# A change to a kernel

A Trainium2 kernel in raw Bass. Each change is traced through the code before it is run; then its result is given, and at the end why.

## The inputs

From the reference program:

~~~python
kernel_name = 'mk_gnn_resnorm_d2_gnn_r8_87b8c1'
~~~

The reference program's inputs, by name, type and shape:

~~~text
x: float32 [6250, 128]
src: int32 [206250]
dst: int32 [206250]
edge_type_5: int32 [206250]
edge_type_8: int32 [206250]
edge_weight1: float32 [206250, 1]
L0_gnn_W_in: float32 [8, 128, 128]
L0_gnn_W_hid: float32 [8, 128, 128]
L0_gnn_W_out: float32 [8, 128, 128]
L1_gnn_weight: float32 [5, 128, 128]
L1_gnn_gate_weight: float32 [5, 128]
L1_gnn_gate_bias: float32 [5, 1]
L1_gnn_bias: float32 [128]
~~~

## The kernel

This version passes the check below. Parts that the changes do not touch are left out, as marked.

~~~python
import concourse.bass as bass
from concourse import mybir
from contextlib import ExitStack
f32 = mybir.dt.float32
i32 = mybir.dt.int32
ALU = mybir.AluOpType
ACT = mybir.ActivationFunctionType
AX = mybir.AxisListType
P = 128
N_NODES = 6250
N_EDGES = 206250
D = 128
R0, R1 = 8, 5
SLOTS_PER_NODE = 8
LAYERS = 4
GATED = 3
TW = 13
HALVES = 2
TI = TW * HALVES
GROUP = TW * P
ITERS = -(-N_EDGES // (TI * P))
GROUPS = ITERS * HALVES
WIN = 64
BLOCK = 100
BLOCKS = -(-N_NODES // BLOCK)
NPAD = BLOCKS * BLOCK
LAST_ROWS = N_NODES - (BLOCKS - 1) * BLOCK
LAG = 2
MAIN_BLOCKS = ITERS - LAG
CHUNK = 1664
NCHUNK = 4
CW = CHUNK // 4
# ... lines 33 to 48 stand in the diff
    with ExitStack() as ctx:
        def sb(name, shape, dt=f32):
            return ctx.enter_context(nc.sbuf_tensor(name, shape, dt))
        def ps(name, shape, dt=f32):
            return ctx.enter_context(nc.psum_tensor(name, shape, dt))
        def sem(name):
            return ctx.enter_context(nc.semaphore(name))
        sums = sb("sums", [P, SUMS])
        residual = sb("residual", [P, NPAD])
        src_i = sb("src_i", [P, GROUPS, TW], i32)
        dst_i = sb("dst_i", [P, GROUPS, TW], i32)
        type_i = [sb(f"type{r}_i", [P, GROUPS, TW], i32) for r in (R0, R1)]
        row_of = [sb(f"row_of_{r}", [P, GROUPS, TW]) for r in (R0, R1)]
        weight_of = [sb("edge_weight", [P, GROUPS, TW]), sb("one_weight", [P, GROUPS, TW])]
        dst_of = sb("dst_of", [P, GROUPS, 2, TW])
        base_row = sb("base_row", [1, GROUPS], i32)
        base_all = sb("base_all", [P, GROUPS], i32)
        base_least = sb("base_least", [P, ITERS, HALVES], i32)
        base_f = sb("base_f", [P, GROUPS])
        base_least_f = sb("base_least_f", [P, GROUPS])
        src_row = sb("src_row", [P, GROUPS, TW])
        base_over = sb("base_over", [P, GROUPS])
# ... lines 71 to 75 left out
        iota_i = sb("iota_i", [P, CHUNK], i32)
        iota_f = sb("iota_f", [P, CHUNK])
        ident = sb("ident", [P, P])
        rows_now = [sb(f"rows_now{v}", [P, TW], i32) for v in range(HALVES)]
        weight_now = [sb(f"weight_now{v}", [P, TW]) for v in range(HALVES)]
        dst_now = [sb(f"dst_now{v}", [P, 2, TW]) for v in range(HALVES)]
        gathered = sb("gathered", [P, TI, D])
        onehot = [sb(f"onehot{v}", [P, TW, WIN]) for v in range(HALVES)]
        dst_shift = sb("dst_shift", [P, NCHUNK, TW])
        wide_onehot = sb("wide_onehot", [P, CHUNK])
        weights = [sb(f"weights{i}", [P, SLOTS_PER_NODE * D]) for i in range(3)]
        weights.append(sb("weights3", [P, GCOLS]))
# ... lines 88 to 95 stand in the diff
        stats = sb("stats", [BLOCK, 6])
        mean_var = sb("mean_var", [BLOCK, 2])
        std = sb("std", [BLOCK, 1])
# ... lines 99 to 105 stand in the diff
        x_turns = [turned, window[0]]
# ... lines 107 to 120 stand in the diff
        rows_stored = [sem(f"rows_stored{i}") for i in range(2)]
        check_step = sem("check_step")
        check_summed = sem("check_summed")
        iota_placed = sem("iota_placed")
        rows_staged = [sem(f"rows_staged{v}") for v in range(HALVES)]
        edges_staged = sem("edges_staged")
# ... lines 127 to 130 left out
        windows_added = sem("windows_added")
# ... lines 132 to 140 left out
        norm_turned = sem("norm_turned")
        logits_ready = sem("logits_ready")
        gates_ready = sem("gates_ready")
        out_stored = [sem(f"out_stored{i}") for i in range(2)]
        shifted = sem("shifted")
# ... lines 146 to 155 stand in the diff
            if buf == 0:
                within = b if not isinstance(b, int) or b < MAIN_BLOCKS else MAIN_BLOCKS + TAIL_BUF[:b - MAIN_BLOCKS].count(0)
                return USES0_FIRST + USES0_LAYER * layer + within
            return USES1_FIRST + USES1_LAYER * layer + TAIL_BUF[:b - MAIN_BLOCKS].count(1)
        def out_uses(b, buf):
            if buf == 0:
                return b if not isinstance(b, int) or b < MAIN_BLOCKS else MAIN_BLOCKS + TAIL_BUF[:b - MAIN_BLOCKS].count(0)
# ... lines 163 to 193 stand in the diff
            load_x(0, 0)
# ... lines 195 to 225 stand in the diff
                for b, buf in zip(TAIL, TAIL_BUF):
                    store_rows(layer, b, buf)
            with sp.Fori(0, MAIN_BLOCKS) as b:
                store_out(b, 0)
            for b, buf in zip(TAIL, TAIL_BUF):
                store_out(b, buf, LAST_ROWS if b == BLOCKS - 1 else BLOCK)
            sp.wait_ge(out_stored[0], 16 * USES0_LAYER)
            sp.wait_ge(out_stored[1], 16 * USES1_LAYER)
# ... lines 234 to 272 stand in the diff
                with pool.Fori(0, ITERS) as t:
                    for v in range(HALVES):
                        pool.wait_ge(rows_staged[v], t + (layer * ITERS + 1))
                        pool.sem_inc(windows_begun, 1)
                        for j in range(TW):
                            nc.gpsimd.indirect_dma_start(
                                gathered[:, v * TW + j, :], None, tables[layer % 2],
                                bass.IndirectOffsetOnAxis(ap=rows_now[v][:, j:j + 1], axis=0)
# ... lines 281 to 318 stand in the diff
                    if layer == GATED:
                        act.wait_ge(windows_added, added)
                        act.wait_ge(y_ready, m)
                        nc.scalar.activation(relu_t[:, :], sums[:, nodes(b)], ACT.Relu,
                                             bias=bias_col[:, 0:1]).then_inc(relu_ready, 1)
                    act.wait_ge(variance_ready, m + 1)
                    nc.scalar.activation(std[:, :], mean_var[:, 1:2], ACT.Sqrt,
# ... lines 326 to 361 stand in the diff
            nc.vector.tensor_reduce(checks[:, 0:1], inside, AX.XY, ALU.max).then_inc(check_step, 1)
            nc.vector.tensor_reduce(checks[:, 1:2], inside, AX.XY, ALU.min).then_inc(check_step, 1)
            nc.vector.tensor_reduce(checks[:, 2:3], base_over[:, :], AX.X, ALU.min).then_inc(check_step, 1)
            dve.wait_ge(check_step, 4)
            nc.vector.tensor_scalar(checks[:, 3:4], checks[:, 0:1], float(WIN), None, ALU.is_ge).then_inc(check_step, 1)
            nc.vector.tensor_scalar(checks[:, 4:6], checks[:, 1:3], 0.0, None, ALU.is_lt).then_inc(check_step, 1)
            dve.wait_ge(check_step, 6)
            nc.vector.tensor_reduce(bad_edges[:, :], checks[:, 3:6], AX.X, ALU.add).then_inc(check_step, 1)
            dve.wait_ge(check_summed, 1)
# ... lines 371 to 385 stand in the diff
                    dve.wait_ge(relu_ready, m - BLOCKS + 1)
                    nc.vector.tensor_tensor(y_t[buf][:, :], relu_t[:, :], residual[:, nodes(b)], ALU.add
                                            ).then_inc(y_ready, 1)
                else:
                    nc.vector.tensor_tensor(y_t[buf][:, :], sums[:, nodes(b)], residual[:, nodes(b)], ALU.add
                                            ).then_inc(y_ready, 1)
            def layernorm(layer, b, buf):
                m = norm_number(layer, b)
                dve.wait_ge(y_turned, m + 1)
                nc.vector.bn_stats(stats[:, :], turned[0:BLOCK, 0:D])
                dve.drain()
                nc.vector.bn_aggr(mean_var[:, :], stats[:, :]).then_inc(variance_ready, 1)
                dve.wait_ge(std_ready, m + 1)
                nc.vector.reciprocal(rstd[:, :], std[:, :]).then_inc(rstd_ready, 1)
                dve.wait_ge(rstd_ready, m + 1)
                if layer == GATED and not (isinstance(b, int) and out_uses(b, buf) == 0):
                    dve.wait_ge(out_stored[buf], 16 * out_uses(b, buf))
                nc.vector.tensor_scalar(norm[buf][:, :], turned[0:BLOCK, 0:D], mean_var[:, 0:1], rstd[:, 0:1],
                                        ALU.subtract, ALU.mult).then_inc(norm_ready, 1)
            def gate_logits(layer, b, buf):
                m, n = norm_number(layer, b), block_number(layer, b)
# ... lines 407 to 413 stand in the diff
                    layernorm(layer, b, buf)
                if layer == 2:
# ... lines 416 to 422 stand in the diff
                dve.wait_ge(sums_cleared, layer + 1)
            def sorted_layer(layer):
                k0 = layer * GROUPS
                def onehots(k, v):
                    dve.wait_ge(edges_staged, k + 1)
                    for j in range(TW):
                        last = nc.vector.tensor_scalar(onehot[v][:, j, :], iota_ps[:, 0:WIN], dst_now[v][:, 0, j:j + 1],
                                                       weight_now[v][:, j:j + 1], ALU.is_equal, ALU.mult)
                    last.then_inc(onehots_ready, 1)
                def add_window(t, k, v):
                    start = dve.value_load(base_row[0:1, bass.ds(t * HALVES + v, 1)], min_val=0, max_val=N_NODES - 1)
                    dve.wait_ge(tiles_summed, (k - k0) * TW + (layer * ITERS * TI + TW))
# ... lines 435 to 440 stand in the diff
                    if b is not None and layer >= 2:
                        if layer == 2:
                            dve.wait_ge(windows_added, k + 2)
                        read_y(layer, b, 0)
                    add_window(t, k, 0)
                    if not last:
# ... lines 447 to 460 stand in the diff
                    iteration(t, None)
                iteration(LAG, 0)
                with dve.Fori(LAG + 1, ITERS - 1) as t:
                    iteration(t, t - LAG)
# ... lines 465 to 480 stand in the diff
                                                           None, ALU.add)
                        last.then_inc(shifted, 1)
                        dve.wait_ge(shifted, t * HALVES + (k0 + v + 1))
                        for j in range(TW):
                            for q in range(NCHUNK):
                                m = t * (TI * NCHUNK) + ((n0 + v * TW + j) * NCHUNK + q)
                                nc.vector.tensor_scalar(wide_onehot[:, :], iota_f[:, :], dst_shift[:, q, j:j + 1],
                                                        weight_now[v][:, j:j + 1], ALU.is_equal, ALU.mult
                                                        ).then_inc(wide_ready, 1)
# ... lines 490 to 495 stand in the diff
                    tail_block(layer, 0, 0)
                    with dve.Fori(1, MAIN_BLOCKS) as b:
                        tail_block(layer, b, 0)
                for b, buf in zip(TAIL, TAIL_BUF):
# ... lines 500 to 502 left out
                for layer in range(LAYERS):
                    sorted_layer(layer)
            with dve.Else():
                for layer in range(LAYERS):
# ... lines 507 to 541 stand in the diff
            def turn_y(layer, b, buf):
                m = norm_number(layer, b)
                pe.wait_ge(y_ready, m + 1)
                nc.tensor.transpose(turned[0:BLOCK, 0:D], y_t[buf][:, :], ident[:, :]).then_inc(y_turned, 1)
            def turn_norm(layer, b, buf):
                m = norm_number(layer, b)
                pe.wait_ge(norm_ready, m + 1)
                nc.tensor.transpose(turned[:, P:P + BLOCK], norm[buf][:, :], ident[0:BLOCK, 0:BLOCK]
                                    ).then_inc(norm_turned, 1)
            def multiply_block(layer, b, buf):
                n = block_number(layer, b)
                pe.wait_ge(rows_ready, n)
                multiply(layer, n, buf)
            def tail_block(layer, b, buf):
                if layer >= 2:
                    turn_y(layer, b, buf)
                if layer == 2:
                    turn_norm(layer, b, buf)
                if layer < GATED:
                    multiply_block(layer, b, buf)
            def sorted_layer(layer):
                def tile(c, v, j):
                    s = v * TW + j
# ... lines 565 to 571 stand in the diff
                        pe.wait_ge(onehots_ready, k + v + 1)
                        pe.wait_ge(windows_added, k + v + 1)
                        for j in range(TW):
                            tile(c, v, j)
                            if b is None:
# ... lines 577 to 591 stand in the diff
                with pe.Fori(0, ITERS) as t:
                    for s in range(TI):
                        pe.wait_ge(landed[s], 16 * t + 16 * (layer * ITERS + 1))
                        for q in range(NCHUNK):
                            m = t * (TI * NCHUNK) + ((n0 + s) * NCHUNK + q)
                            pe.wait_ge(wide_ready, m + 1)
                            for a in range(4):
                                last = nc.tensor.matmul(product[:, a, 0:CW], gathered[:, s, :],
                                                        wide_onehot[:, a * CW:(a + 1) * CW], start=True, stop=True)
                            last.then_inc(wide_summed, 1)
                with pe.Fori(0, MAIN_BLOCKS) as b:
                    tail_block(layer, b, 0)
                for b, buf in zip(TAIL, TAIL_BUF):
# ... lines 605 to 613 left out
_INS = ['x', 'src', 'dst', 'edge_type_5', 'edge_type_8', 'edge_weight1', 'L0_gnn_W_in', 'L0_gnn_W_hid',
        'L0_gnn_W_out', 'L1_gnn_weight', 'L1_gnn_gate_weight', 'L1_gnn_gate_bias', 'L1_gnn_bias']
def kernel(**inputs):
# ... lines 617 to 621 left out
    for name in _INS:
        a = np.ascontiguousarray(inputs[name])
        arrays[f"in_{name}"] = a
        args.append(nc.dram_tensor(f"in_{name}", a.shape, mybir.dt.from_np(a.dtype), kind="ExternalInput").ap())
    args.append(nc.dram_tensor("out_0", (N_NODES, D), f32, kind="ExternalOutput").ap())
# ... lines 627 to 629 left out
~~~

## The check

Each version is built for the chip and then run in the instruction-level simulator with its race detector on. The run must end, and the outputs must be finite and agree with the reference within bounds. A version can fail by a data race, a semaphore race, a deadlock, NaN or inf, wrong values, a read of memory that it has not written, or a refusal by the build. The simulator fills memory that was never written with NaN and refuses most reads of bytes that still belong to an earlier tile.

## Change 1, to the kernel above

~~~diff
--- before.py
+++ after.py
@@ -33,16 +33,20 @@
 SUMS = CHUNK * NCHUNK
 EPS = 1e-5
 GCOLS = R1 * D + R1
-FULL_GROUPS = N_EDGES // GROUP
-LEFT = N_EDGES - FULL_GROUPS * GROUP
-LEFT_P, LEFT_J = LEFT // TW, LEFT % TW
-USES0_FIRST, USES1_FIRST = (BLOCKS + 1) // 2, BLOCKS // 2
+LAST_WINDOW = N_EDGES - GROUP
+REPEATED = GROUPS * GROUP - N_EDGES
+LOADS = 3
+LOAD_GROUPS = (GROUPS - 1) // LOADS
+XBLOCKS = -(-N_NODES // P)
+XLAST = N_NODES - (XBLOCKS - 1) * P
+XPARTS = [(0, XLAST // 16 * 16), (XLAST // 16 * 16, XLAST)]
+USES0_FIRST, USES1_FIRST = XBLOCKS // 2 + len(XPARTS), XBLOCKS // 2
 TAIL = list(range(MAIN_BLOCKS, BLOCKS))
 TAIL_BUF = [(i + 1) % 2 for i in range(len(TAIL))]
 USES0_LAYER = MAIN_BLOCKS + TAIL_BUF.count(0)
 USES1_LAYER = TAIL_BUF.count(1)
 assert SUMS >= NPAD and SUMS >= N_NODES + WIN and ITERS * TI * P - N_EDGES < GROUP
-assert FULL_GROUPS == GROUPS - 1
+assert LOADS * LOAD_GROUPS == GROUPS - 1 and XBLOCKS % 2 == 1 and 0 < REPEATED < GROUP
 def gnn_program(nc, x, src, dst, type5, type8, edge_w, w_in, w_hid, w_out, w_gated, gate_w, gate_b, bias, out):
     tables = [nc.dram_tensor(f"table{i}", (NPAD * SLOTS_PER_NODE, D), f32, kind="Internal").ap() for i in range(2)]
     table_rows = [t.rearrange("(n r) o -> n (r o)", r=SLOTS_PER_NODE) for t in tables]
@@ -88,8 +92,8 @@
         bias_col = sb("bias_col", [P, 1])
         gate_b_row = sb("gate_b_row", [1, R1])
         gate_b_all = sb("gate_b_all", [P, R1])
-        x_in = [sb(f"x_in{i}", [BLOCK, D]) for i in range(2)]
-        h_t = [sb(f"h_t{i}", [P, BLOCK]) for i in range(2)]
+        x_in = [sb(f"x_in{i}", [P, D]) for i in range(2)]
+        h_t = [sb(f"h_t{i}", [P, P]) for i in range(2)]
         relu_t = sb("relu_t", [P, BLOCK])
         y_t = [sb(f"y_t{i}", [P, BLOCK]) for i in range(2)]
         norm = [sb(f"norm{i}", [BLOCK, D]) for i in range(2)]
@@ -99,7 +103,7 @@
         rstd = sb("rstd", [BLOCK, 1])
         logits = sb("logits", [BLOCK, R1])
         gates = sb("gates", [BLOCK, R1])
-        rows_out = [sb(f"rows_out{i}", [BLOCK, SLOTS_PER_NODE * D]) for i in range(2)]
+        rows_out = [sb(f"rows_out{i}", [P, SLOTS_PER_NODE * D]) for i in range(2)]
         window = [ps(f"window{v}", [P, 512]) for v in range(HALVES)]
         product = ps("product", [P, 4, 512])
         turned = ps("turned", [P, 512])
@@ -107,14 +111,13 @@
         iota_ps = ps("iota_ps", [P, 512])
         edges_loaded = sem("edges_loaded")
         first_loaded = sem("first_loaded")
-        weights_loaded = sem("weights_loaded")
         consts_made = sem("consts_made")
         index_step = sem("index_step")
-        weight_cleared = sem("weight_cleared")
         x_loaded = [sem(f"x_loaded{i}") for i in range(2)]
-        x_cleared = sem("x_cleared")
+        small_loaded = sem("small_loaded")
         x_turned = sem("x_turned")
         h_ready = sem("h_ready")
+        residual_cleared = sem("residual_cleared")
         residual_kept = sem("residual_kept")
         multiplied = sem("multiplied")
         rows_ready = sem("rows_ready")
@@ -146,10 +149,9 @@
         wide_ready = sem("wide_ready")
         wide_summed = sem("wide_summed")
         wide_added = sem("wide_added")
-        EDGE_DMAS = 4 * 5 + 3 + 1
-        WEIGHT_DMAS = 6
+        SMALL_DMAS = 13
         def block_number(layer, b):
-            return BLOCKS * (layer + 1) + b
+            return XBLOCKS + BLOCKS * layer + b if layer >= 0 else b
         def norm_number(layer, b):
             return BLOCKS * (layer - 2) + b
         def buffer_uses(layer, b, buf):
@@ -163,31 +165,24 @@
             return TAIL_BUF[:b - MAIN_BLOCKS].count(1)
         def nodes(b):
             return bass.ds(b * BLOCK, BLOCK)
-        def load_edges(eng, to, array, fill):
-            full, left = FULL_GROUPS * GROUP, LEFT_P * TW
-            eng.dma_start(to[:, 0:FULL_GROUPS, :],
-                          array[0:full].rearrange("(g p j) -> p g j", p=P, j=TW)).then_inc(edges_loaded, 16)
-            eng.dma_start(to[0:LEFT_P, FULL_GROUPS, :],
-                          array[full:full + left].rearrange("(p j) -> p j", j=TW)).then_inc(edges_loaded, 16)
-            eng.dma_start(to[LEFT_P:LEFT_P + 1, FULL_GROUPS, 0:LEFT_J],
-                          array[full + left:N_EDGES].rearrange("(p j) -> p j", p=1)).then_inc(edges_loaded, 16)
-            if fill:
-                eng.dma_start(to[LEFT_P:LEFT_P + 1, FULL_GROUPS, LEFT_J:TW],
-                              array[N_EDGES - (TW - LEFT_J):N_EDGES].rearrange("(p j) -> p j", p=1)
-                              ).then_inc(edges_loaded, 16)
-                eng.dma_start(to[LEFT_P + 1:P, FULL_GROUPS, :],
-                              array[N_EDGES - (P - LEFT_P - 1) * TW:N_EDGES].rearrange("(p j) -> p j", j=TW)
-                              ).then_inc(edges_loaded, 16)
+        edge_arrays = [(src_i, src), (type_i[0], type8), (dst_i, dst),
+                       (weight_of[0], edge_w.rearrange("e o -> (e o)")), (type_i[1], type5)]
+        def edge_part(array, first, windows):
+            return array[bass.ds(first, windows * GROUP)].rearrange("(g p j) -> p g j", p=P, j=TW)
         block = ctx.enter_context(nc.Block())
         @block.sync
         def _(sp):
-            def load_x(b, buf, rows=BLOCK):
-                sp.dma_start(x_in[buf][0:rows, :], x[bass.ds(b * BLOCK, rows), :]).then_inc(x_loaded[buf], 16)
+            def load_x(b, buf, rows=P):
+                sp.dma_start(x_in[buf][0:rows, :], x[bass.ds(b * P, rows), :]).then_inc(x_loaded[buf], 16)
+            def store_first(b, buf, part=(0, P)):
+                sp.wait_ge(rows_ready, b + 1)
+                sp.dma_start(table_rows[0][bass.ds(b * P + part[0], part[1] - part[0]), :],
+                             rows_out[buf][part[0]:part[1], :]).then_inc(rows_stored[buf], 16)
             def store_rows(layer, b, buf):
                 sp.wait_ge(rows_ready, block_number(layer, b) + 1)
                 cols = R1 * D if layer + 1 == GATED else SLOTS_PER_NODE * D
                 sp.dma_start(table_rows[(layer + 1) % 2][nodes(b), 0:cols],
-                             rows_out[buf][:, 0:cols]).then_inc(rows_stored[buf], 16)
+                             rows_out[buf][0:BLOCK, 0:cols]).then_inc(rows_stored[buf], 16)
             def store_out(b, buf, rows=BLOCK):
                 sp.wait_ge(norm_ready, norm_number(GATED, b) + 1)
                 sp.dma_start(out[bass.ds(b * BLOCK, rows), :], norm[buf][0:rows, :]).then_inc(out_stored[buf], 16)
@@ -195,31 +190,19 @@
             load_x(1, 1)
             sp.dma_start(weights[0][:, :].rearrange("d (r o) -> d r o", r=R0),
                          w_in.rearrange("r d o -> d r o")).then_inc(first_loaded, 16)
-            load_edges(sp, dst_i, dst, True)
-            sp.wait_ge(weight_cleared, 1)
-            load_edges(sp, weight_of[0], edge_w.rearrange("e o -> (e o)"), False)
-            load_edges(sp, type_i[1], type5, True)
-            for to, w in ((weights[1], w_hid), (weights[2], w_out)):
-                sp.dma_start(to[:, :].rearrange("d (r o) -> d r o", r=R0),
-                             w.rearrange("r d o -> d r o")).then_inc(weights_loaded, 16)
-            sp.dma_start(weights[3][:, 0:R1 * D].rearrange("d (r o) -> d r o", r=R1),
-                         w_gated.rearrange("r d o -> d r o")).then_inc(weights_loaded, 16)
-            with nc.allow_non_contiguous_dma(reason="small transposed vectors"):
-                sp.dma_start(weights[3][:, R1 * D:GCOLS], gate_w.rearrange("r d -> d r")).then_inc(weights_loaded, 16)
-                sp.dma_start(bias_col[:, :], bias.rearrange("(d o) -> d o", o=1)).then_inc(weights_loaded, 16)
-                sp.dma_start(gate_b_row[:, :], gate_b.rearrange("r o -> o r")).then_inc(weights_loaded, 16)
-            with sp.Fori(0, BLOCKS // 2 - 1) as i:
+            with sp.Fori(0, XBLOCKS // 2 - 1) as i:
                 sp.wait_ge(x_turned, 2 * i + 1)
                 load_x(2 * i + 2, 0)
                 sp.wait_ge(x_turned, 2 * i + 2)
                 load_x(2 * i + 3, 1)
                 for buf in range(2):
-                    store_rows(-1, 2 * i + buf, buf)
-            sp.wait_ge(x_turned, BLOCKS - 2)
-            sp.wait_ge(x_cleared, 1)
-            load_x(BLOCKS - 1, 0, LAST_ROWS)
-            for b in range(BLOCKS - 3, BLOCKS):
-                store_rows(-1, b, b % 2)
+                    store_first(2 * i + buf, buf)
+            sp.wait_ge(x_turned, XBLOCKS - 2)
+            load_x(XBLOCKS - 1, 0, XLAST)
+            for b in range(XBLOCKS - 3, XBLOCKS - 1):
+                store_first(b, b % 2)
+            for part in XPARTS:
+                store_first(XBLOCKS - 1, 0, part)
             for layer in range(LAYERS - 1):
                 with sp.Fori(0, MAIN_BLOCKS) as b:
                     store_rows(layer, b, 0)
@@ -234,39 +217,63 @@
         @block.gpsimd
         def _(pool):
             nc.gpsimd.iota(iota_i[:, :], pattern=[[1, CHUNK]], base=0, channel_multiplier=0).then_inc(consts_made, 1)
+            nc.gpsimd.memset(ident[:, :], 0.0).then_inc(consts_made, 1)
+            pool.wait_ge(consts_made, 2)
+            nc.gpsimd.affine_select(out=ident[:, :], in_=ident[:, :], compare_op=ALU.not_equal, fill=1.0,
+                                    base=0, pattern=[[-1, P]], channel_multiplier=1).then_inc(consts_made, 1)
+            nc.gpsimd.tensor_copy(iota_f[:, :], iota_i[:, :]).then_inc(consts_made, 1)
+            nc.gpsimd.memset(weight_of[1][:, :, :], 1.0).then_inc(consts_made, 1)
             nc.gpsimd.iota(base_least[:, :, :], pattern=[[BLOCK, ITERS], [0, HALVES]], base=-BLOCK * (LAG - 1),
                            channel_multiplier=0).then_inc(consts_made, 1)
-            nc.gpsimd.memset(ident[:, :], 0.0).then_inc(consts_made, 1)
-            nc.gpsimd.memset(weight_of[1][:, :, :], 1.0).then_inc(consts_made, 1)
-            pool.wait_ge(consts_made, 4)
-            nc.gpsimd.tensor_copy(iota_f[:, :], iota_i[:, :]).then_inc(consts_made, 1)
-            nc.gpsimd.affine_select(out=ident[:, :], in_=ident[:, :], compare_op=ALU.not_equal, fill=1.0,
-                                    base=0, pattern=[[-1, P]], channel_multiplier=1).then_inc(consts_made, 1)
-            nc.gpsimd.affine_select(out=weight_of[1][:, GROUPS - 1, :], in_=weight_of[1][:, GROUPS - 1, :],
-                                    compare_op=ALU.is_ge, fill=0.0, base=LEFT - 1, pattern=[[-1, TW]],
-                                    channel_multiplier=-TW).then_inc(consts_made, 1)
-            pool.wait_ge(weights_loaded, 16 * WEIGHT_DMAS)
+            pool.wait_ge(consts_made, 6)
+            nc.gpsimd.iota(base_least[:, ITERS - 1, HALVES - 1:HALVES], pattern=[[0, 1]],
+                           base=BLOCK * (MAIN_BLOCKS + 1), channel_multiplier=0).then_inc(consts_made, 1)
+            small = [0]
+            def load_small(to, array):
+                small[0] += 1
+                pool.dma_start(to, array).then_inc(small_loaded, 16)
+                pool.wait_ge(small_loaded, 16 * small[0])
+            for to, array in edge_arrays:
+                load_small(to[:, GROUPS - 1, :], array[LAST_WINDOW:N_EDGES].rearrange("(p j) -> p j", j=TW))
+            with nc.allow_non_contiguous_dma(reason="first destination of each window, small transposed vectors"):
+                load_small(base_row[0:1, 0:GROUPS - 1],
+                           dst.rearrange("(o e) -> o e", o=1)[:, 0:(GROUPS - 1) * GROUP:GROUP])
+                load_small(base_row[0:1, GROUPS - 1:GROUPS],
+                           dst.rearrange("(o e) -> o e", o=1)[:, LAST_WINDOW:LAST_WINDOW + 1])
+                load_small(gate_b_row[:, :], gate_b.rearrange("r o -> o r"))
+                load_small(bias_col[:, :], bias.rearrange("(d o) -> d o", o=1))
+                load_small(weights[3][:, R1 * D:GCOLS], gate_w.rearrange("r d -> d r"))
+            for to, w, r in ((weights[1], w_hid, R0), (weights[2], w_out, R0), (weights[3], w_gated, R1)):
+                load_small(to[:, 0:r * D].rearrange("d (r o) -> d r o", r=r), w.rearrange("r d o -> d r o"))
+            assert small[0] == SMALL_DMAS
             nc.gpsimd.partition_broadcast(gate_b_all[:, :], gate_b_row[:, :]).then_inc(consts_made, 1)
-            pool.wait_ge(edges_loaded, 16 * EDGE_DMAS)
             nc.gpsimd.partition_broadcast(base_all[:, :], base_row[:, :]).then_inc(index_step, 1)
+            nc.gpsimd.tensor_copy(base_least_f[:, :], base_least[:, :, :].rearrange("p a b -> p (a b)")
+                                  ).then_inc(index_step, 1)
+            pool.wait_ge(index_step, 2)
+            nc.gpsimd.tensor_copy(base_f[:, :], base_all[:, :]).then_inc(index_step, 1)
+            pool.wait_ge(edges_loaded, 16 * LOADS * 3)
             nc.gpsimd.tensor_scalar(src_row[:, :, :], src_i[:, :, :], float(SLOTS_PER_NODE), None,
                                     ALU.mult).then_inc(index_step, 1)
-            for k in range(2):
-                nc.gpsimd.tensor_copy(row_of[k][:, :, :], type_i[k][:, :, :]).then_inc(index_step, 1)
+            nc.gpsimd.tensor_copy(row_of[0][:, :, :], type_i[0][:, :, :]).then_inc(index_step, 1)
             nc.gpsimd.tensor_copy(dst_of[:, :, 1, :], dst_i[:, :, :]).then_inc(index_step, 1)
-            nc.gpsimd.tensor_copy(base_least_f[:, :], base_least[:, :, :].rearrange("p a b -> p (a b)")
-                                  ).then_inc(index_step, 1)
             pool.wait_ge(index_step, 6)
-            nc.gpsimd.tensor_copy(base_f[:, :], base_all[:, :]).then_inc(index_step, 1)
-            for k in range(2):
-                nc.gpsimd.tensor_tensor(row_of[k][:, :, :], row_of[k][:, :, :], src_row[:, :, :],
-                                        ALU.add).then_inc(index_step, 1)
-            pool.wait_ge(index_step, 9)
+            nc.gpsimd.tensor_tensor(row_of[0][:, :, :], row_of[0][:, :, :], src_row[:, :, :],
+                                    ALU.add).then_inc(index_step, 1)
             nc.gpsimd.tensor_tensor(dst_of[:, :, 0, :], dst_of[:, :, 1, :],
                                     base_f[:, :].unsqueeze(2).to_broadcast([P, GROUPS, TW]),
                                     ALU.subtract).then_inc(index_step, 1)
             nc.gpsimd.tensor_tensor(base_over[:, :], base_f[:, :], base_least_f[:, :],
                                     ALU.subtract).then_inc(index_step, 1)
+            pool.wait_ge(edges_loaded, 16 * LOADS * len(edge_arrays))
+            for w in weight_of:
+                nc.gpsimd.affine_select(out=w[:, GROUPS - 1, :], in_=w[:, GROUPS - 1, :], compare_op=ALU.is_ge,
+                                        fill=0.0, base=-REPEATED, pattern=[[1, TW]], channel_multiplier=TW
+                                        ).then_inc(index_step, 1)
+            nc.gpsimd.tensor_copy(row_of[1][:, :, :], type_i[1][:, :, :]).then_inc(index_step, 1)
+            pool.wait_ge(index_step, 12)
+            nc.gpsimd.tensor_tensor(row_of[1][:, :, :], row_of[1][:, :, :], src_row[:, :, :],
+                                    ALU.add).then_inc(index_step, 1)
             for layer in range(LAYERS):
                 pool.wait_ge(rows_stored[0], 16 * (USES0_FIRST + USES0_LAYER * layer))
                 pool.wait_ge(rows_stored[1], 16 * (USES1_FIRST + USES1_LAYER * layer))
@@ -281,38 +288,44 @@
                                 ).then_inc(landed[v * TW + j], 16)
         @block.scalar
         def _(act):
-            load_edges(act, src_i, src, True)
-            load_edges(act, type_i[0], type8, True)
-            with nc.allow_non_contiguous_dma(reason="first destination of each window"):
-                act.dma_start(base_row[0:1, :], dst.rearrange("(o e) -> o e", o=1)[:, 0:N_EDGES:GROUP]
-                              ).then_inc(edges_loaded, 16)
             def rows_from_product(layer, n, uses, buf):
+                rows = BLOCK if layer >= 0 else XLAST if isinstance(n, int) and n == XBLOCKS - 1 else P
                 act.wait_ge(multiplied, n + 1)
                 if uses is not None:
                     act.wait_ge(rows_stored[buf], 16 * uses)
                 if layer + 1 == GATED:
-                    act.wait_ge(logits_ready, norm_number(layer, n - BLOCKS * (layer + 1)) + 1)
+                    act.wait_ge(logits_ready, n - (XBLOCKS + BLOCKS * layer) + 1)
                     nc.scalar.activation(gates[:, :], logits[:, :], ACT.Sigmoid).then_inc(gates_ready, 1)
-                    act.wait_ge(gates_ready, norm_number(layer, n - BLOCKS * (layer + 1)) + 1)
+                    act.wait_ge(gates_ready, n - (XBLOCKS + BLOCKS * layer) + 1)
                     for r in range(R1):
-                        last = nc.scalar.activation(rows_out[buf][:, r * D:(r + 1) * D],
+                        last = nc.scalar.activation(rows_out[buf][0:BLOCK, r * D:(r + 1) * D],
                                                     product[0:BLOCK, 2 * buf + r // 4, (r % 4) * D:(r % 4 + 1) * D],
                                                     ACT.Copy, scale=gates[:, r:r + 1])
                 else:
-                    last = nc.scalar.activation(rows_out[buf][:, :].rearrange("p (a b) -> p a b", a=2),
-                                                product[0:BLOCK, 2 * buf:2 * buf + 2, :], ACT.Copy)
+                    last = nc.scalar.activation(rows_out[buf][0:rows, :].rearrange("p (a b) -> p a b", a=2),
+                                                product[0:rows, 2 * buf:2 * buf + 2, :], ACT.Copy)
                 last.then_inc(rows_ready, 1)
+            def load_edges(a, part):
+                to, array = edge_arrays[a]
+                act.dma_start(to[:, bass.ds(part * LOAD_GROUPS, LOAD_GROUPS), :],
+                              edge_part(array, part * (LOAD_GROUPS * GROUP), LOAD_GROUPS)).then_inc(edges_loaded, 16)
             for b in range(2):
                 rows_from_product(-1, b, None, b)
-            with act.Fori(1, BLOCKS // 2) as i:
+            for a in range(len(edge_arrays)):
+                with act.Fori(0, LOADS) as part:
+                    load_edges(a, part)
+                    for buf in range(2):
+                        i = part + (1 + a * LOADS)
+                        rows_from_product(-1, 2 * i + buf, i, buf)
+            with act.Fori(1 + len(edge_arrays) * LOADS, XBLOCKS // 2) as i:
                 for buf in range(2):
                     rows_from_product(-1, 2 * i + buf, i, buf)
-            rows_from_product(-1, BLOCKS - 1, BLOCKS // 2, 0)
+            rows_from_product(-1, XBLOCKS - 1, XBLOCKS // 2, 0)
             def turn_block(layer, b, buf, added):
                 n = block_number(layer, b)
                 if layer < 2:
                     act.wait_ge(windows_added, added)
-                    nc.scalar.activation(h_t[buf][:, :], sums[:, nodes(b)], ACT.Relu).then_inc(h_ready, 1)
+                    nc.scalar.activation(h_t[buf][:, 0:BLOCK], sums[:, nodes(b)], ACT.Relu).then_inc(h_ready, 1)
                     rows_from_product(layer, n, buffer_uses(layer, b, buf), buf)
                 else:
                     m = norm_number(layer, b)
@@ -326,36 +339,47 @@
                                          bias=eps_col[0:BLOCK, 0:1]).then_inc(std_ready, 1)
                     if layer + 1 == GATED:
                         act.wait_ge(norm_turned, m + 1)
-                        nc.scalar.activation(h_t[buf][:, :], turned[:, P:P + BLOCK], ACT.Copy).then_inc(h_ready, 1)
+                        nc.scalar.activation(h_t[buf][:, 0:BLOCK], turned[:, P:P + BLOCK], ACT.Copy).then_inc(h_ready, 1)
                         rows_from_product(layer, n, buffer_uses(layer, b, buf), buf)
-            act.wait_ge(weights_loaded, 16 * WEIGHT_DMAS)
+            act.wait_ge(small_loaded, 16 * SMALL_DMAS)
             act.wait_ge(check_step, 1)
             for layer in range(LAYERS):
                 base = 2 + layer * GROUPS
                 with act.Fori(0, MAIN_BLOCKS) as b:
                     turn_block(layer, b, 0, (b + LAG) * HALVES + base)
                 for b, buf in zip(TAIL, TAIL_BUF):
-                    turn_block(layer, b, buf, base + GROUPS)
+                    turn_block(layer, b, buf, base + GROUPS - (b == MAIN_BLOCKS))
         @block.vector
         def _(dve):
-            nc.vector.memset(weight_of[0][:, GROUPS - 1, :], 0.0).then_inc(weight_cleared, 1)
+            nc.vector.memset(residual[:, N_NODES:NPAD], 0.0).then_inc(residual_cleared, 1)
             nc.vector.memset(ones_col[:, :], 1.0).then_inc(check_step, 1)
             nc.vector.memset(eps_col[:, :], EPS)
             dve.sem_inc(windows_added, 2)
-            def keep_x(n, buf):
+            def keep_x(n, buf, rows=P):
                 dve.wait_ge(x_turned, n + 1)
-                nc.vector.tensor_copy(h_t[buf][:, :], x_turns[buf][:, 0:BLOCK]).then_inc(h_ready, 1)
-                nc.vector.tensor_copy(residual[:, nodes(n)], x_turns[buf][:, 0:BLOCK]).then_inc(residual_kept, 1)
+                nc.vector.tensor_copy(h_t[buf][:, 0:rows], x_turns[buf][:, 0:rows]).then_inc(h_ready, 1)
+                nc.vector.tensor_copy(residual[:, bass.ds(n * P, rows)], x_turns[buf][:, 0:rows]
+                                      ).then_inc(residual_kept, 1)
             keep_x(0, 0)
             keep_x(1, 1)
-            with dve.Fori(1, BLOCKS // 2) as i:
+            with dve.Fori(1, XBLOCKS // 2) as i:
                 for buf in range(2):
                     dve.wait_ge(multiplied, 2 * i + buf - 1)
                     keep_x(2 * i + buf, buf)
-            nc.vector.memset(x_in[0][:, :], 0.0).then_inc(x_cleared, 1)
-            dve.wait_ge(multiplied, BLOCKS - 2)
-            keep_x(BLOCKS - 1, 0)
-            dve.wait_ge(index_step, 11)
+            dve.wait_ge(multiplied, XBLOCKS - 2)
+            keep_x(XBLOCKS - 1, 0, XLAST)
+            def stage(layer, t, v):
+                g, kind = t * HALVES + v, int(layer == GATED)
+                nc.vector.tensor_copy(rows_now[v][:, :], row_of[kind][:, bass.ds(g, 1), :].rearrange("p a j -> p (a j)")
+                                      ).then_inc(rows_staged[v], 1)
+                nc.vector.tensor_copy(weight_now[v][:, :],
+                                      weight_of[kind][:, bass.ds(g, 1), :].rearrange("p a j -> p (a j)"))
+                nc.vector.tensor_copy(dst_now[v][:, :, :],
+                                      dst_of[:, bass.ds(g, 1), :, :].rearrange("p a c j -> p (a c) j")
+                                      ).then_inc(edges_staged, 1)
+            dve.wait_ge(index_step, 13)
+            for v in range(HALVES):
+                stage(0, 0, v)
             dve.wait_ge(consts_made, 8)
             nc.vector.tensor_copy(iota_ps[:, 0:WIN], iota_f[:, 0:WIN]).then_inc(iota_placed, 1)
             inside = dst_of[:, :, 0, :]
@@ -371,15 +395,6 @@
             nc.vector.tensor_scalar(spread_ok[:, :], iota_ps[0:1, 256:257], 0.0, None, ALU.is_equal
                                     ).then_inc(check_step, 1)
             dve.wait_ge(check_step, 8)
-            def stage(layer, t, v):
-                g, kind = t * HALVES + v, int(layer == GATED)
-                nc.vector.tensor_copy(rows_now[v][:, :], row_of[kind][:, bass.ds(g, 1), :].rearrange("p a j -> p (a j)")
-                                      ).then_inc(rows_staged[v], 1)
-                nc.vector.tensor_copy(weight_now[v][:, :],
-                                      weight_of[kind][:, bass.ds(g, 1), :].rearrange("p a j -> p (a j)"))
-                nc.vector.tensor_copy(dst_now[v][:, :, :],
-                                      dst_of[:, bass.ds(g, 1), :, :].rearrange("p a c j -> p (a c) j")
-                                      ).then_inc(edges_staged, 1)
             def read_y(layer, b, buf):
                 m = norm_number(layer, b)
                 if layer == GATED:
@@ -407,7 +422,7 @@
                 dve.wait_ge(multiplied, n + 1)
                 nc.vector.tensor_tensor(logits[:, :], product[0:BLOCK, 2 * buf + 1, D:D + R1],
                                         gate_b_all[0:BLOCK, :], ALU.add).then_inc(logits_ready, 1)
-                nc.vector.tensor_copy(residual[:, nodes(b)], h_t[buf][:, :]).then_inc(residual_kept, 1)
+                nc.vector.tensor_copy(residual[:, nodes(b)], h_t[buf][:, 0:BLOCK]).then_inc(residual_kept, 1)
             def tail_block(layer, b, buf):
                 if layer >= 2:
                     read_y(layer, b, buf)
@@ -416,7 +431,7 @@
                     gate_logits(layer, b, buf)
             def clear_sums(layer):
                 if layer in (1, 2):
-                    dve.wait_ge(h_ready, BLOCKS * (layer + 1))
+                    dve.wait_ge(h_ready, XBLOCKS + BLOCKS * layer)
                 if layer == GATED:
                     dve.wait_ge(y_ready, BLOCKS)
                 nc.vector.memset(sums[:, :], 0.0).then_inc(sums_cleared, 1)
@@ -435,6 +450,10 @@
                     dve.wait_ge(windows_added, k + 2)
                     at = sums[:, bass.ds(start, WIN)]
                     nc.vector.tensor_tensor(at, at, window[v][:, 0:WIN], ALU.add).then_inc(windows_added, 1)
+                def add_norm(b, buf):
+                    layernorm(layer, b, buf)
+                    if layer == 2:
+                        gate_logits(layer, b, buf)
                 def iteration(t, b, last=False):
                     k = t * HALVES + k0
                     onehots(k + 1, 1)
@@ -447,14 +466,18 @@
                         stage(layer, t + 1, 0)
                         onehots(k + 2, 0)
                     if b is not None and layer >= 2:
-                        layernorm(layer, b, 0)
-                    if b is not None and layer == 2:
-                        gate_logits(layer, b, 0)
+                        add_norm(b, 0)
+                    if last and layer >= 2:
+                        if layer == 2:
+                            dve.wait_ge(windows_added, k + 3)
+                        read_y(layer, TAIL[0], TAIL_BUF[0])
+                        add_norm(TAIL[0], TAIL_BUF[0])
                     add_window(t, k + 1, 1)
                     if not last:
                         stage(layer, t + 1, 1)
-                stage(layer, 0, 0)
-                stage(layer, 0, 1)
+                if layer > 0:
+                    stage(layer, 0, 0)
+                    stage(layer, 0, 1)
                 onehots(k0, 0)
                 clear_sums(layer)
                 with dve.Fori(0, LAG) as t:
@@ -465,16 +488,16 @@
                 iteration(ITERS - 1, ITERS - 1 - LAG, last=True)
                 if layer == 2:
                     dve.wait_ge(windows_added, 2 + k0 + GROUPS)
-                for b, buf in zip(TAIL, TAIL_BUF):
+                for b, buf in zip(TAIL[1:], TAIL_BUF[1:]):
                     tail_block(layer, b, buf)
             def unsorted_layer(layer):
                 k0, n0 = layer * GROUPS, layer * ITERS * TI
                 clear_sums(layer)
-                with dve.Fori(0, ITERS) as t:
+                def stage_both(t):
+                    for u in range(HALVES):
+                        stage(layer, t, u)
+                def sum_iteration(t):
                     for v in range(HALVES):
-                        if v == 0:
-                            for u in range(HALVES):
-                                stage(layer, t, u)
                         dve.wait_ge(edges_staged, (t + 1) * HALVES + k0)
                         for q in range(NCHUNK):
                             last = nc.vector.tensor_scalar(dst_shift[:, q, :], dst_now[v][:, 1, :], float(-q * CHUNK),
@@ -490,6 +513,12 @@
                                 dve.wait_ge(wide_summed, m + 1)
                                 at = sums[:, q * CHUNK:(q + 1) * CHUNK].rearrange("p (a b) -> p a b", a=4)
                                 nc.vector.tensor_tensor(at, at, product[:, :, 0:CW], ALU.add).then_inc(wide_added, 1)
+                if layer > 0:
+                    stage_both(0)
+                sum_iteration(0)
+                with dve.Fori(1, ITERS) as t:
+                    stage_both(t)
+                    sum_iteration(t)
                 dve.wait_ge(wide_added, (layer + 1) * ITERS * TI * NCHUNK)
                 dve.sem_inc(windows_added, GROUPS)
                 if layer >= 2:
@@ -507,35 +536,35 @@
                     unsorted_layer(layer)
         @block.tensor
         def _(pe):
-            def turn_x(n, buf, uses, rows=BLOCK):
+            def turn_x(n, buf, uses, rows=P):
                 pe.wait_ge(x_loaded[buf], 16 * (uses + 1))
-                nc.tensor.transpose(x_turns[buf][:, 0:BLOCK], x_in[buf][:, :],
-                                    ident[0:BLOCK, 0:BLOCK]).then_inc(x_turned, 1)
-            def multiply(layer, n, buf):
+                nc.tensor.transpose(x_turns[buf][:, 0:rows], x_in[buf][0:rows, :],
+                                    ident[0:rows, 0:rows]).then_inc(x_turned, 1)
+            def multiply(layer, n, buf, rows=BLOCK):
                 pe.wait_ge(h_ready, n + 1)
                 w = weights[layer + 1]
                 cols = GCOLS if layer + 1 == GATED else SLOTS_PER_NODE * D
-                nc.tensor.matmul(product[0:BLOCK, 2 * buf, :], h_t[buf][:, :], w[:, 0:512], start=True, stop=True)
-                nc.tensor.matmul(product[0:BLOCK, 2 * buf + 1, 0:cols - 512], h_t[buf][:, :], w[:, 512:cols],
+                nc.tensor.matmul(product[0:rows, 2 * buf, :], h_t[buf][:, 0:rows], w[:, 0:512], start=True, stop=True)
+                nc.tensor.matmul(product[0:rows, 2 * buf + 1, 0:cols - 512], h_t[buf][:, 0:rows], w[:, 512:cols],
                                  start=True, stop=True).then_inc(multiplied, 1)
-            pe.wait_ge(consts_made, 7)
+            pe.wait_ge(consts_made, 3)
             turn_x(0, 0, 0)
             turn_x(1, 1, 0)
             pe.wait_ge(first_loaded, 16)
-            multiply(-1, 0, 0)
-            multiply(-1, 1, 1)
-            with pe.Fori(1, BLOCKS // 2) as i:
+            multiply(-1, 0, 0, P)
+            multiply(-1, 1, 1, P)
+            with pe.Fori(1, XBLOCKS // 2) as i:
                 for buf in range(2):
                     pe.wait_ge(residual_kept, 2 * i + (buf - 1))
                     turn_x(2 * i + buf, buf, i)
                 for buf in range(2):
                     pe.wait_ge(rows_ready, 2 * i + (buf - 1))
-                    multiply(-1, 2 * i + buf, buf)
-            pe.wait_ge(residual_kept, BLOCKS - 2)
-            turn_x(BLOCKS - 1, 0, BLOCKS // 2)
-            pe.wait_ge(rows_ready, BLOCKS - 2)
-            multiply(-1, BLOCKS - 1, 0)
-            pe.wait_ge(weights_loaded, 16 * WEIGHT_DMAS)
+                    multiply(-1, 2 * i + buf, buf, P)
+            pe.wait_ge(residual_kept, XBLOCKS - 2)
+            turn_x(XBLOCKS - 1, 0, XBLOCKS // 2, XLAST)
+            pe.wait_ge(rows_ready, XBLOCKS - 2)
+            multiply(-1, XBLOCKS - 1, 0, XLAST)
+            pe.wait_ge(small_loaded, 16 * SMALL_DMAS)
             pe.wait_ge(check_step, 7)
             nc.tensor.matmul(iota_ps[0:1, 256:257], bad_edges[:, :], ones_col[:, :], start=True, stop=True
                              ).then_inc(check_summed, 1)
@@ -565,7 +594,7 @@
                     pe.wait_ge(landed[s], 16 * c + 16)
                     nc.tensor.matmul(window[v][:, 0:WIN], gathered[:, s, :], onehot[v][:, j, :],
                                      start=(j == 0), stop=(j == TW - 1)).then_inc(tiles_summed, 1)
-                def iteration(t, b):
+                def iteration(t, b, last=False):
                     c = t + layer * ITERS
                     k = t * HALVES + layer * GROUPS
                     for v in range(HALVES):
@@ -577,15 +606,22 @@
                                 continue
                             if layer >= 2 and (v, j) == (0, 6):
                                 turn_y(layer, b, 0)
-                            if layer == 2 and (v, j) == (1, 4):
+                            if layer == 2 and (v, j) == (1, 2 if last else 4):
                                 turn_norm(layer, b, 0)
-                            if layer < GATED and (v, j) == (1, 8):
+                            if layer < GATED and (v, j) == (1, 4 if last else 8):
                                 multiply_block(layer, b, 0)
+                            if last and layer >= 2 and (v, j) == (1, 6):
+                                turn_y(layer, TAIL[0], TAIL_BUF[0])
+                            if last and layer == 2 and (v, j) == (1, 8):
+                                turn_norm(layer, TAIL[0], TAIL_BUF[0])
+                            if last and layer < GATED and (v, j) == (1, 10):
+                                multiply_block(layer, TAIL[0], TAIL_BUF[0])
                 with pe.Fori(0, LAG) as t:
                     iteration(t, None)
-                with pe.Fori(LAG, ITERS) as t:
+                with pe.Fori(LAG, ITERS - 1) as t:
                     iteration(t, t - LAG)
-                for b, buf in zip(TAIL, TAIL_BUF):
+                iteration(ITERS - 1, ITERS - 1 - LAG, last=True)
+                for b, buf in zip(TAIL[1:], TAIL_BUF[1:]):
                     tail_block(layer, b, buf)
             def unsorted_layer(layer):
                 n0 = layer * ITERS * TI
~~~

### Trace

1. Hunks in order.
- Constants: the last window becomes an overlapping one (LAST_WINDOW, REPEATED), edge loads go in LOADS parts, and x is cut into XBLOCKS of 128 rows.
- Buffers: `x_in`, `h_t` and `rows_out` grow to 128 rows or columns.
- Semaphores: `small_loaded` and `residual_cleared` are new; `weights_loaded`, `weight_cleared` and `x_cleared` go.
- sync: edge and weight loads leave; `store_first` is added.
- gpsimd: constants reordered, 13 small DMAs, index work split around two waits on `edges_loaded`.
- scalar: `load_edges` runs between row copies, on `edges_loaded`.
- vector: `keep_x` by 128 rows; layer 0 is staged early; block 60 moves into the last iteration.
- tensor: row counts, an earlier start, and block 60 in the last iteration.

2. Constants. ITERS = 62, GROUPS = 124, BLOCKS = 63, MAIN_BLOCKS = 60, TAIL = [60, 61, 62], TAIL_BUF = [1, 0, 1]. LAST_WINDOW = 204586, REPEATED = 206336 - 206250 = 86, LOAD_GROUPS = 41 and 3*41 = 123. XBLOCKS = 49, XLAST = 106, XPARTS = (0,96), (96,106). USES0_FIRST = 26, USES1_FIRST = 24. Both asserts hold. `h_t` grows by 224 bytes per partition in all, so space is no matter.

3. x path. sync loads blocks 0 and 1, the loop (23 trips) loads 2 to 47 and stores 0 to 45, then block 48 is loaded with 106 rows, 46 and 47 are stored, and 48 goes in two parts. `rows_stored[0]` gets 24 + 2 = 26 increments of 16, as USES0_FIRST says. The old padding memset of `x_in` is gone; is any unwritten row read? `turn_x(..., XLAST)` reads `x_in[0][0:106, :]`, `multiply` reads `h_t[0][:, 0:106]`, and the copy uses `rows = XLAST`. Residual columns 6250 to 6299 come from the DVE memset. Table rows 6250 up are not gathered, since sources are below 6250. Closed.

4. Block numbers. `clear_sums` waits `h_ready` for 49 + 63 = 112 at layer 1 and 175 at layer 2, the exact totals of `keep_x` plus earlier turns. `n - (XBLOCKS + BLOCKS * layer) + 1` at layer 2 is b + 1, which matches `logits_ready`.

5. Pool constants. iota is 1, memset 2, affine_select 3, iota_f 4, ones weights 5, base_least 6, the second iota 7, gate broadcast 8. PE waits 3, which covers `ident`; DVE waits 8. The 13 small loads are counted: 5 + 2 + 3 + 3. Each is followed by its own wait, so none shares `small_loaded` while in flight.

6. Is the second iota into `base_least` ordered with the `base_least_f` copy? The Pool has no wait for `consts_made` 7 in between. Both work partition by partition, and the Trainium skill's GPSIMD page says a core starts the next instruction when it has finished its share, the danger being partitions that another core wrote. Thirteen DMAs issued from that queue and their waits also lie between. That leaves it a weak spot rather than a demonstrated race.

7. Index counts. base_all 1, base_least_f 2, base_f 3, src_row 4, row_of[0] 5, dst_of 6, sums 7 to 9, the two selects 10 and 11, row_of[1] copy 12, its sum 13; DVE waits 13. The select keeps 13p + j >= 86, so exactly the repeated edges get weight zero.

8. Edge loads. scalar runs `for a in range(len(edge_arrays))` with `act.Fori(0, LOADS)`: 15 DMAs, in the order src, type8, dst, edge weight, type5, each `.then_inc(edges_loaded, 16)`. Their total is 240. The Pool waits twice: `pool.wait_ge(edges_loaded, 16 * LOADS * 3)` = 144, and later 240. After 144 it reads `src_i`, `type_i[0]` and `dst_i`, the destinations of DMAs 1 to 9.

9. Can 144 be reached by something other than DMAs 1 to 9? Between issues, ACT runs `rows_from_product`, whose waits are `multiplied` and `rows_stored`; none names `edges_loaded`. So after issuing DMA 9 (a = 2, part = 2), ACT does blocks 20 and 21 and issues DMA 10 (edge weight, part 0) whether DMA 9 has landed or not. DMA 10 adds to the same semaphore. If 15 engines of DMA 9 have posted (143) and DMA 10 posts one, the wait passes with a part of `dst_i` stale. Nothing makes DMA 10 wait for the Pool's wait either.

10. Does the one ACT queue order them? The Trainium skill's DMA page says completion is not FIFO per issuing engine, that in-flight DMAs sharing one semaphore can fill each other's count, and that the cure is one semaphore per in-flight slot. The removed code waited only for its whole count, 16 * EDGE_DMAS, so no partial count existed there. The second wait, 240, is the whole count and is sound. The first is a wait that different increments can meet.

11. Other shared semaphores. `rows_stored[0]` has two part stores in flight, yet the next waiters want 16 * 26, the whole count. `x_loaded` is per buffer, and each reload follows `x_turned`, which follows the prior wait.

12. Last iteration. For t = 61, block 59 and then block 60 are handled. ACT waits base + 123 for block 60; `base_least` of the last window is 6100, so window 123 cannot touch nodes 6000 to 6099. At layer 2 PE does turn_norm 59 at (1,2), multiply 59 at (1,4), turn_y 60 at (1,6), turn_norm 60 at (1,8), multiply 60 at (1,10). DVE does add_norm 59, waits k + 3, read_y 60, add_norm 60, then adds window 123. Each PE wait of these steps is met by a DVE or ACT step that precedes any need for later PE work; no cycle. `turned` is rewritten at (1,6) only after multiply 59, which waited for the ACT read through `h_ready`, and after DVE's earlier reads through the later `y_ready`.

13. Early staging. Layer 0 is staged once before the branch; `if layer > 0` stops a second staging in both paths, so `rows_staged` and `edges_staged` counts hold.

14. Weighing. Values, shapes and the pipeline hold. The remaining fault is the partial count of 144 on a semaphore fed by 15 unordered DMAs; it exists on any schedule as a missing order, though a checker that takes one queue's DMAs as FIFO would let it by. The base_least read ranks below it. The forecast is a semaphore race on `edges_loaded`.

Verdict before the run: it fails with a semaphore race (chance of passing: 36 in 100).

### Result

The version failed with a data race.

~~~text
RaceCondition: Single-core race (core 0)
READ(base_least) without proper synchronization with prior op WRITE(base_least) which is Pool instruction #12, but this READ is only synchronized with Pool instructions through #11.
Prior Instruction I-218 :  PL Iota wait:S[consts_made]>=6 out=[dt.int32@base_least_set+123:[[124, 128], [1, 1]]] pattern=[[0, 1]] base=6100 channel_multiplier=0  update:S[consts_made]++1
Current Instruction I-247 :  PL TensorCopy out=[dt.float32@base_least_f_set:[[124, 128], [1, 124]]] in=[dt.int32@base_least_set:[[124, 128], [1, 124]]]  update:S[index_step]++1
~~~

## Trying a fix

Step 6 saw the place but ranked it too low. The write is Pool instruction #12, I-218, the second iota into column 123 of `base_least`. The read, I-247, covers all 124 columns for `base_least_f` and is synchronized only through #11. `pool.wait_ge(consts_made, 6)` stands before that iota, which makes count 7; the `small_loaded` waits see only DMAs. The change's added override lacks its own wait. A repair needs a wait for 7 before the read; placed before the gate broadcast, it also precedes increment 8.

Steps 9 and 10 name a second missing order: DMA 10 can help fill the 144 on `edges_loaded`. Giving the last two arrays their own semaphore makes both waits whole counts.

~~~diff
--- before.py
+++ after.py
@@ -111,4 +111,5 @@
         iota_ps = ps("iota_ps", [P, 512])
         edges_loaded = sem("edges_loaded")
+        late_loaded = sem("late_loaded")
         first_loaded = sem("first_loaded")
         consts_made = sem("consts_made")
@@ -247,4 +248,5 @@
                 load_small(to[:, 0:r * D].rearrange("d (r o) -> d r o", r=r), w.rearrange("r d o -> d r o"))
             assert small[0] == SMALL_DMAS
+            pool.wait_ge(consts_made, 7)
             nc.gpsimd.partition_broadcast(gate_b_all[:, :], gate_b_row[:, :]).then_inc(consts_made, 1)
             nc.gpsimd.partition_broadcast(base_all[:, :], base_row[:, :]).then_inc(index_step, 1)
@@ -266,5 +268,5 @@
             nc.gpsimd.tensor_tensor(base_over[:, :], base_f[:, :], base_least_f[:, :],
                                     ALU.subtract).then_inc(index_step, 1)
-            pool.wait_ge(edges_loaded, 16 * LOADS * len(edge_arrays))
+            pool.wait_ge(late_loaded, 16 * LOADS * (len(edge_arrays) - 3))
             for w in weight_of:
                 nc.gpsimd.affine_select(out=w[:, GROUPS - 1, :], in_=w[:, GROUPS - 1, :], compare_op=ALU.is_ge,
@@ -309,5 +311,6 @@
                 to, array = edge_arrays[a]
                 act.dma_start(to[:, bass.ds(part * LOAD_GROUPS, LOAD_GROUPS), :],
-                              edge_part(array, part * (LOAD_GROUPS * GROUP), LOAD_GROUPS)).then_inc(edges_loaded, 16)
+                              edge_part(array, part * (LOAD_GROUPS * GROUP), LOAD_GROUPS)
+                              ).then_inc(edges_loaded if a < 3 else late_loaded, 16)
             for b in range(2):
                 rows_from_product(-1, b, None, b)
~~~

The wait for 7 counts the second iota before `base_least_f` is made, and seven increments precede it, so it can be met. `edges_loaded` now ends at 144 and `late_loaded` at 96; the Pool waits for each total. One semaphore is added where the change had removed one on balance. The failing read came before the edge work and the moved block 60, so a later fault may still be hidden there, though the counts recounted for block 60 agree. Chance of passing: 77 in 100.

The patched version passed the check.

The pass bears out the cause: the wait for 7 orders the second iota before the copy, a cure with one wait. The gate broadcast, too, can no longer start before that iota completes. The `late_loaded` split takes away the partial count of 144, but no run tested either edit alone, and none reported a race on `edges_loaded`. The patched version was not run on a chip.

## Why change 1 failed

The message decides the case: for this race detector, a Pool read of bytes that an earlier Pool instruction wrote needs a wait or an explicit drain that covers that write's completion, and the instructions between the two did not stand in for it. Before the change, `base_least` had one write, covered by `pool.wait_ge(consts_made, 4)`.

On a chip harm is unlikely. Both operands span 128 partitions from partition 0, so each Q7 core reads the 16 partitions it wrote. The Trainium skill's GPSIMD page warns of partitions that a different core wrote, so page and message part here.

The trace in hindsight. Step 6 went wrong. It saw "no wait for `consts_made` 7 in between", then called it "a weak spot rather than a demonstrated race". It weighed the cores' partitions and the DMAs in between, and did not ask whether the race detector counts either. The miss holds on every schedule, and the failing read comes before the wait for 144 in the Pool's program, so step 14 ranked it wrongly below `edges_loaded`, and its forecast of a semaphore race there is not what the run reported.

The second fault, steps 9 and 10, stands by argument: DMA 10's increments are ordered neither after the wait for 144 nor after the increments which that wait counts. Step 9 misnames the blocks in between: with a = 2 and part = 2, `i` is 2 + 1 + 6 = 9, so ACT does blocks 18 and 19 before DMA 10, not 20 and 21; the argument is unchanged. No run shows this fault. The patched version lacks it: its waits want all 144 of `edges_loaded` and all 96 of `late_loaded`.

To carry over. When a Pool instruction reads bytes that an earlier Pool instruction wrote, number the write's increment and find, before the read, a wait that cannot pass without it. This race detector asks for that, or for an explicit drain, even where each Q7 core reads only what it wrote. Waits for DMAs that were themselves issued without a wait for that write do not count.
